# Semaphore bookkeeping for the output store buffer and for reuse of the shared PSUM pair before each input transpose

A Trainium2 kernel in raw Bass, reviewed for correctness before it was run.

## The reference

~~~python
import numpy as np
import jax
import jax.numpy as jnp
def _softmax(x, axis=-1):
    return jax.nn.softmax(x, axis=axis)
def _gelu(x):
    return jax.nn.gelu(x, approximate=True)
def _silu(x):
    return jax.nn.silu(x)
def _sigmoid(x):
    return jax.nn.sigmoid(x)
def _layernorm(x, axis=-1, eps=1e-05):
    m = jnp.mean(x, axis=axis, keepdims=True)
    v = jnp.var(x, axis=axis, keepdims=True)
    return (x - m) / jnp.sqrt(v + eps)
def _scatter_add(tgt, idx, src, axis=0):
    return tgt.at[idx].add(src)
def _segment_sum(src, seg, n):
    return jax.ops.segment_sum(src, seg, n)
kernel_name = 'mk_seq_postln_d1_jaxref_r4_719219'
def setup_inputs(seed: int=0):
    np.random.seed(seed)
    _w = jnp.asarray
    def _L0_attn_setup():
        import jax, jax.numpy as jnp
        import numpy as np
        D_MODEL, D_STATE, DT_RANK = (256, 16, 64)
        B_SZ, T_LEN = (2, 512)
        key = jax.random.key(seed)
        k1, k2, k3, k4 = jax.random.split(key, 4)
        x = jax.random.normal(k1, (B_SZ, T_LEN, D_MODEL), dtype=jnp.float32)
        W_xproj = jax.random.normal(k2, (DT_RANK + 2 * D_STATE, D_MODEL), dtype=jnp.float32) / np.sqrt(D_MODEL)
        W_dt = 0.01 * jax.random.normal(k3, (D_MODEL, DT_RANK), dtype=jnp.float32)
        b_dt = jax.random.uniform(k4, (D_MODEL,), dtype=jnp.float32, minval=-np.log(D_STATE), maxval=np.log(D_STATE))
        A_log = jnp.log(jnp.arange(1, D_STATE + 1, dtype=jnp.float32))[None, :].repeat(D_MODEL, axis=0)
        Dp = jnp.ones((D_MODEL,), dtype=jnp.float32)
        return {'x': x, 'W_xproj': W_xproj, 'W_dt': W_dt, 'b_dt': b_dt, 'A_log': A_log, 'Dp': Dp}
    _L0_attn_in = _L0_attn_setup()
    def _L0_ffn_setup():
        import jax, jax.numpy as jnp
        import numpy as np
        DIM = 256
        HIDDEN = 768
        SCALE = 1.0 / 127.0
        def _dequant(w_int, dtype):
            return w_int.astype(dtype) * jnp.asarray(SCALE, dtype)
        key = jax.random.key(seed)
        k_x, k_g, k_u, k_d = jax.random.split(key, 4)
        x = jax.random.normal(k_x, (4, 512, DIM), dtype=jnp.float32)
        w_gate = jax.random.randint(k_g, (HIDDEN, DIM), -127, 128, dtype=jnp.int32)
        w_up = jax.random.randint(k_u, (HIDDEN, DIM), -127, 128, dtype=jnp.int32)
        w_down = jax.random.randint(k_d, (DIM, HIDDEN), -127, 128, dtype=jnp.int32)
        return {'x': x, 'w_gate': w_gate, 'w_up': w_up, 'w_down': w_down}
    _L0_ffn_in = _L0_ffn_setup()
    _d = {'L0_attn_x': _L0_attn_in['x'], 'L0_attn_W_xproj': _L0_attn_in['W_xproj'], 'L0_attn_W_dt': _L0_attn_in['W_dt'], 'L0_attn_b_dt': _L0_attn_in['b_dt'], 'L0_attn_A_log': _L0_attn_in['A_log'], 'L0_attn_Dp': _L0_attn_in['Dp'], 'L0_ffn_w_gate': _L0_ffn_in['w_gate'], 'L0_ffn_w_up': _L0_ffn_in['w_up'], 'L0_ffn_w_down': _L0_ffn_in['w_down']}
    _x0 = _d['L0_attn_x']
    _d['L0_attn_x'] = jax.random.normal(jax.random.fold_in(jax.random.key(seed), 1), (16, 1024, 256), dtype=_x0.dtype)
    del _x0
    return _d
def reference(L0_attn_x, L0_attn_W_xproj, L0_attn_W_dt, L0_attn_b_dt, L0_attn_A_log, L0_attn_Dp, L0_ffn_w_gate, L0_ffn_w_up, L0_ffn_w_down):
    def _L0_attn_ref(x, W_xproj, W_dt, b_dt, A_log, Dp):
        import jax, jax.numpy as jnp
        import numpy as np
        D_MODEL, D_STATE, DT_RANK = (256, 16, 64)
        B_SZ, T_LEN = (2, 512)
        dt_rank = W_dt.shape[1]
        d_s = A_log.shape[1]
        xz = jnp.einsum('btd,pd->btp', x, W_xproj)
        dt_raw = xz[..., :dt_rank]
        Bm = xz[..., dt_rank:dt_rank + d_s]
        Cm = xz[..., dt_rank + d_s:]
        dt = jax.nn.softplus(jnp.einsum('btr,dr->btd', dt_raw, W_dt) + b_dt)
        A = -jnp.exp(A_log)
        dA = jnp.exp(dt[..., None] * A)
        dBx = dt[..., None] * Bm[:, :, None, :] * x[..., None]
        def step(h, inp):
            dA_t, dBx_t, C_t = inp
            h = dA_t * h + dBx_t
            y = jnp.einsum('bds,bs->bd', h, C_t)
            return (h, y)
        h0 = jnp.zeros((x.shape[0], x.shape[2], d_s), dtype=x.dtype)
        _, ys = jax.lax.scan(step, h0, (dA.transpose(1, 0, 2, 3), dBx.transpose(1, 0, 2, 3), Cm.transpose(1, 0, 2)))
        out = ys.transpose(1, 0, 2)
        return out + Dp * x
    def _L0_ffn_ref(x, w_gate, w_up, w_down):
        import jax, jax.numpy as jnp
        import numpy as np
        DIM = 256
        HIDDEN = 768
        SCALE = 1.0 / 127.0
        def _dequant(w_int, dtype):
            return w_int.astype(dtype) * jnp.asarray(SCALE, dtype)
        wg = _dequant(w_gate, x.dtype)
        wu = _dequant(w_up, x.dtype)
        wd = _dequant(w_down, x.dtype)
        gate = jnp.einsum('bsd,hd->bsh', x, wg)
        up = jnp.einsum('bsd,hd->bsh', x, wu)
        h = jax.nn.silu(gate) * up
        return jnp.einsum('bsh,dh->bsd', h, wd)
    x = L0_attn_x
    x = _layernorm(x + _L0_attn_ref(x, L0_attn_W_xproj, L0_attn_W_dt, L0_attn_b_dt, L0_attn_A_log, L0_attn_Dp), axis=-1)
    x = _layernorm(x + _L0_ffn_ref(x, L0_ffn_w_gate, L0_ffn_w_up, L0_ffn_w_down), axis=-1)
    return x
_drawn_inputs = setup_inputs
def setup_inputs(seed=0):
    import zlib
    import numpy as np
    out = dict(_drawn_inputs(seed))
    spreads = {'L0_attn_Dp': (1.0, 0.2)}
    factors = {}
    for name, (base, spread) in spreads.items():
        noise = np.random.default_rng([zlib.crc32(name.encode()), seed]).standard_normal(out[name].shape)
        drawn = base * np.exp(spread * noise) if base else spread * noise
        out[name] = jnp.asarray(drawn.astype(out[name].dtype))
    for name, factor in factors.items():
        out[name] = (out[name] * factor).astype(out[name].dtype)
    return out
~~~

## The kernel before

This version passed the check below.

~~~python
from contextlib import ExitStack
import concourse.bass as bass
from concourse import mybir
P = 128
F32 = mybir.dt.float32
BF16 = mybir.dt.bfloat16
F16 = mybir.dt.float16
I32 = mybir.dt.int32
ALU = mybir.AluOpType
ACT = mybir.ActivationFunctionType
T = 512
EPS = 1e-5
QUANT = 127.0
X1_SCALE = 2.0 ** 11
H_SCALE = 2.0 ** -1
POOL_STATES = (0, 2, 4, 6, 8, 10, 12, 14)
B_AHEAD = 2
Y_LAG = 2
def mamba_ffn_block(nc, x, w_xproj, w_dt, b_dt, a_log, d_skip, w_gate, w_up, w_down, out):
    BATCH, SEQ, D = x.shape
    N = a_log.shape[1]
    R = w_dt.shape[1]
    HID = w_gate.shape[0]
    DH = D // P
    NH = HID // P
    TT = T // P
    CHUNKS = BATCH * SEQ // T
    BC = 2 * N
    assert DH == 2 and SEQ == 2 * T and CHUNKS >= 4 and N == 16 and NH == 6 and R == 64 and BC == 32
    NP = len(POOL_STATES)
    ND = N - NP
    assert NP % 2 == 0
    x_chunks = x.rearrange("b (h k p) d -> (b h) p k d", p=P, k=TT)
    out_chunks = out.rearrange("b (h k p) d -> (b h) p k d", p=P, k=TT)
    with ExitStack() as ctx:
        def sb(name, shape, dt):
            return ctx.enter_context(nc.sbuf_tensor(name, shape, dt))
        def ps(name, shape):
            return ctx.enter_context(nc.psum_tensor(name, shape, F32))
        def sem(name):
            return ctx.enter_context(nc.semaphore(name))
        ident = sb("ident", [P, P], F32)
        selector = sb("selector", [3 * BC, BC, P], BF16)
        neg_a = sb("neg_a", [P, DH, N], F32)
        a_raw = sb("a_raw", [P, DH, N], F32)
        skip_raw = sb("skip_raw", [P, DH], F32)
        skip1 = sb("skip1", [P, DH], F32)
        skip_diag = sb("skip_diag", [P, DH, P], F32)
        w_xproj_rows = sb("w_xproj_rows", [R + BC, D], F32)
        w_dt_rows = sb("w_dt_rows", [P, DH, R], F32)
        wt_rank = sb("wt_rank", [P, DH, R], F32)
        wt_bc = sb("wt_bc", [P, DH, 3 * BC], F32)
        wt_dt = sb("wt_dt", [R + 1, DH, P], F32)
        w_int = sb("w_int", [P, 3, NH * D], I32)
        w_float = sb("w_float", [P, 3, NH * D], F32)
        wt_gate = sb("wt_gate", [P, DH, HID], F16)
        wt_up = sb("wt_up", [P, DH, HID], F16)
        wt_down = sb("wt_down", [P, NH, D], F16)
        eps_tile = sb("eps_tile", [P, TT], F32)
        neg_half = sb("neg_half", [P, TT], F32)
        neg_one = sb("neg_one", [P, TT], F32)
        x_in = sb("x_in", [P, TT, D], F32)
        x_t = sb("x_t", [P, 2, DH, T], F32)
        rank_t = sb("rank_t", [R + 1, T], F32)
        bc_parts = sb("bc_parts", [3 * BC, 2, T], BF16)
        bc_rest = sb("bc_rest", [3 * BC, T], F32)
        bc_mid = sb("bc_mid", [BC, T], BF16)
        sp_abs = sb("sp_abs", [P, DH, T], F32)
        sp_exp = sb("sp_exp", [P, DH, T], F32)
        sp_log = sb("sp_log", [P, DH, T], F32)
        dt = sb("dt", [P, 2, DH, T], F32)
        u = sb("u", [P, 2, DH, T], F32)
        b_bc = sb("b_bc", [P, 2, T], F32)
        c_bc = sb("c_bc", [P, 2, T], F32)
        ub = sb("ub", [P, 4, DH, T], F32)
        h = sb("h", [P, 4, DH, T], F32)
        h_carry = sb("h_carry", [P, N, DH], F32)
        z = sb("z", [P, DH, T], F32)
        x1 = sb("x1", [P, TT, D], F32)
        x1_t = sb("x1_t", [P, 2, DH, T], F16)
        tanh_g = sb("tanh_g", [P, T], F32)
        silu_g = sb("silu_g", [P, T], F32)
        hid = sb("hid", [P, 2, T], F32)
        hid16 = sb("hid16", [P, 2, NH, T], F16)
        res = sb("res", [P, TT, D], F32)
        res_n = sb("res_n", [P, TT, D], F32)
        stats = sb("stats", [P, 2, TT, 6], F32)
        mean_var = sb("mean_var", [P, 2, TT, 2], F32)
        var_eps = sb("var_eps", [P, 2, TT], F32)
        rstd = sb("rstd", [P, 2, TT], F32)
        neg_mean = sb("neg_mean", [P, 2, TT], F32)
        shift = sb("shift", [P, 2, TT], F32)
        p_da = ps("p_da", [P, DH, T])
        p_y = ps("p_y", [P, DH, T])
        p_b = ps("p_b", [P, T])
        p_c = ps("p_c", [P, T])
        p_m = ps("p_m", [P, 2, T])
        p_m_flat = p_m[:, :, :].rearrange("p a t -> p (a t)")
        p_m_tok = p_m[:, :, :].rearrange("p a (k d) -> p (a k) d", d=D)
        s_small_in = sem("s_small_in")
        s_w_in = sem("s_w_in")
        s_x_in = sem("s_x_in")
        s_out = sem("s_out")
        s_fill = sem("s_fill")
        s_const = sem("s_const")
        s_ones = sem("s_ones")
        s_wfloat = sem("s_wfloat")
        s_wt_ps = sem("s_wt_ps")
        s_wt = sem("s_wt")
        s_a_exp = sem("s_a_exp")
        s_neg_a = sem("s_neg_a")
        s_skip1 = sem("s_skip1")
        s_skip_diag = sem("s_skip_diag")
        s_xt_ps = sem("s_xt_ps")
        s_xt = sem("s_xt")
        s_proj_ps = sem("s_proj_ps")
        s_part1 = sem("s_part1")
        s_rank = sem("s_rank")
        s_rest = sem("s_rest")
        s_part2 = sem("s_part2")
        s_parts = sem("s_parts")
        s_dt_ps = sem("s_dt_ps")
        s_sp_abs = sem("s_sp_abs")
        s_sp_exp = sem("s_sp_exp")
        s_sp_log = sem("s_sp_log")
        s_dt = sem("s_dt")
        s_u = sem("s_u")
        s_b_ps = sem("s_b_ps")
        s_b = sem("s_b")
        s_ub = sem("s_ub")
        s_da = sem("s_da")
        s_scan = sem("s_scan")
        s_carry = sem("s_carry")
        s_c_ps = sem("s_c_ps")
        s_c = sem("s_c")
        s_hc_dve = sem("s_hc_dve")
        s_hc_pool = sem("s_hc_pool")
        s_y = sem("s_y")
        s_z = sem("s_z")
        s_zt_ps = sem("s_zt_ps")
        s_stats = sem("s_stats")
        s_mean = sem("s_mean")
        s_ln_a = sem("s_ln_a")
        s_ln_b = sem("s_ln_b")
        s_ln = sem("s_ln")
        s_x1 = sem("s_x1")
        s_x1t_ps = sem("s_x1t_ps")
        s_x1_hi = sem("s_x1_hi")
        s_x1_lo = sem("s_x1_lo")
        s_gu_ps = sem("s_gu_ps")
        s_tanh = sem("s_tanh")
        s_silu = sem("s_silu")
        s_hid = sem("s_hid")
        s_hid_hi = sem("s_hid_hi")
        s_hid_lo = sem("s_hid_lo")
        s_o_ps = sem("s_o_ps")
        s_res = sem("s_res")
        s_out_ready = sem("s_out_ready")
        block = ctx.enter_context(nc.Block())
        def wait(eng, s, value):
            if not isinstance(value, int) or value > 0:
                eng.wait_ge(s, value)
        def units(c, s):
            return N * c + (s + 1)
        def wait_hc(eng, c, s):
            if s in POOL_STATES:
                wait(eng, s_hc_pool, NP * c + (POOL_STATES.index(s) + 1))
            else:
                wait(eng, s_hc_dve, ND * c + (sum(q not in POOL_STATES for q in range(s)) + 1))
        def wait_c_read(eng, c, s):
            if s in POOL_STATES:
                wait(eng, s_c, NP * c + (POOL_STATES.index(s) + 1))
            else:
                wait_hc(eng, c, s)
        def unit_at(c, s, k, par):
            if s + k < 0:
                return c - 1, s + k + N, 1 - par
            if s + k >= N:
                return c + 1, s + k - N, 1 - par
            return c, s + k, par
        def over_chunks(eng, step):
            step(0, 0, 0, False, True, True)
            with eng.Fori(0, CHUNKS // 2 - 1) as i:
                step(2 * i + 1, 1, i, True, True, True)
                step(2 * i + 2, 0, i + 1, True, True, True)
            step(CHUNKS - 1, 1, CHUNKS // 2 - 1, True, True, False)
            step(CHUNKS, 0, CHUNKS // 2, True, False, False)
        SMALL_LOADS = 6
        @block.sync
        def _(sp):
            sp.dma_start(x_in[:, :, :], x_chunks[0]).then_inc(s_x_in, 16)
            sp.dma_start(w_xproj_rows[:, :], w_xproj).then_inc(s_small_in, 16)
            sp.dma_start(w_dt_rows[:, :, :], w_dt.rearrange("(h p) r -> p h r", p=P)).then_inc(s_small_in, 16)
            sp.dma_start(wt_dt[R:R + 1, :, :],
                         b_dt.rearrange("(a h p) -> a h p", a=1, p=P)).then_inc(s_small_in, 16)
            sp.dma_start(a_raw[:, :, :], a_log.rearrange("(h p) n -> p h n", p=P)).then_inc(s_small_in, 16)
            for q in range(DH):
                sp.dma_start(skip_raw[:, q:q + 1],
                             d_skip[q * P:(q + 1) * P].rearrange("(p a) -> p a", a=1)).then_inc(s_small_in, 16)
            sp.dma_start(w_int[:, 0, :].rearrange("p (j d) -> p j d", d=D),
                         w_gate.rearrange("(j p) d -> p j d", p=P)).then_inc(s_w_in, 16)
            sp.dma_start(w_int[:, 1, :].rearrange("p (j d) -> p j d", d=D),
                         w_up.rearrange("(j p) d -> p j d", p=P)).then_inc(s_w_in, 16)
            sp.dma_start(w_int[:, 2, :].rearrange("p (q f) -> p q f", q=DH),
                         w_down.rearrange("(q p) f -> p q f", p=P)).then_inc(s_w_in, 16)
            wait(sp, s_xt_ps, 1)
            sp.dma_start(x_in[:, :, :], x_chunks[1]).then_inc(s_x_in, 16)
            def store(c):
                wait(sp, s_out_ready, c + 1)
                sp.dma_start(out_chunks[bass.ds(c, 1)].rearrange("a p k d -> (a p) k d"),
                             res_n[:, :, :]).then_inc(s_out, 16)
            def load(c):
                wait(sp, s_xt_ps, c)
                sp.dma_start(x_in[:, :, :],
                             x_chunks[bass.ds(c, 1)].rearrange("a p k d -> (a p) k d")).then_inc(s_x_in, 16)
            with sp.Fori(0, CHUNKS - 2) as i:
                load(i + 2)
                store(i)
            store(CHUNKS - 2)
            store(CHUNKS - 1)
            sp.wait_ge(s_out, 16 * CHUNKS)
        @block.gpsimd
        def _(pool):
            nc.gpsimd.memset(ident[:, :], 0.0).then_inc(s_fill, 1)
            nc.gpsimd.memset(selector[:, :, :], 0.0).then_inc(s_fill, 1)
            nc.gpsimd.memset(eps_tile[:, :], EPS)
            nc.gpsimd.memset(neg_half[:, :], -0.5)
            nc.gpsimd.memset(neg_one[:, :], -1.0)
            pool.wait_ge(s_fill, 2)
            nc.gpsimd.affine_select(out=ident[:, :], in_=ident[:, :], compare_op=ALU.not_equal, fill=1.0,
                                    base=0, pattern=[[-1, P]], channel_multiplier=1).then_inc(s_const, 1)
            for part in range(3):
                pool.wait_ge(s_const, part + 1)
                nc.gpsimd.affine_select(out=selector[:, :, :], in_=selector[:, :, :], compare_op=ALU.not_equal,
                                        fill=1.0, base=-BC * part, pattern=[[-1, BC], [0, P]],
                                        channel_multiplier=1).then_inc(s_const, 1)
            def third_part(c, par):
                wait(pool, s_part2, 2 * (c + 1))
                nc.gpsimd.tensor_tensor(bc_parts[0:BC, par, :], bc_rest[0:BC, :], bc_mid[:, :],
                                        ALU.subtract).then_inc(s_parts, 1)
            def u_of(c, par):
                wait(pool, s_dt, c + 1)
                nc.gpsimd.tensor_tensor(u[:, par, :, :], dt[:, par, :, :], x_t[:, par, :, :],
                                        ALU.mult).then_inc(s_u, 1)
            def times_b(c, s, par):
                wait(pool, s_u, c + 1)
                wait(pool, s_b, units(c, s))
                wait(pool, s_scan, 2 * units(c, s) - 2 * 4)
                nc.gpsimd.tensor_tensor(ub[:, s % 4, :, :], u[:, par, :, :],
                                        b_bc[:, s % 2:s % 2 + 1, :].broadcast_to([P, DH, T]),
                                        ALU.mult).then_inc(s_ub, 1)
            def times_c(c, s, par, batch):
                i = POOL_STATES.index(s)
                wait(pool, s_c, NP * c + (i + 1))
                wait(pool, s_scan, 2 * units(c, s))
                if par == 0:
                    wait(pool, s_carry, units(batch, s))
                nc.gpsimd.tensor_tensor(h[:, s % 4, :, :], h[:, s % 4, :, :],
                                        c_bc[:, i % 2:i % 2 + 1, :].broadcast_to([P, DH, T]),
                                        ALU.mult).then_inc(s_hc_pool, 1)
            def norm_scalars(k, done, count):
                wait(pool, s_mean, count)
                nc.gpsimd.tensor_tensor(var_eps[:, k, :], mean_var[:, k, :, 1], eps_tile[:, :],
                                        ALU.add).then_inc(s_ln_a, 1)
                nc.gpsimd.tensor_tensor(neg_mean[:, k, :], mean_var[:, k, :, 0], neg_one[:, :],
                                        ALU.mult).then_inc(s_ln_a, 1)
                wait(pool, s_ln_a, 2 * count)
                nc.gpsimd.tensor_tensor(rstd[:, k, :], var_eps[:, k, :], neg_half[:, :],
                                        ALU.pow).then_inc(s_ln_b, 1)
                wait(pool, s_ln_b, count)
                nc.gpsimd.tensor_tensor(shift[:, k, :], neg_mean[:, k, :], rstd[:, k, :],
                                        ALU.mult).then_inc(s_ln, 1)
            def low_half(c, j):
                wait(pool, s_hid_hi, NH * c + (j + 1))
                nc.gpsimd.tensor_tensor(hid16[:, 1, j, :], hid[:, j % 2, :], hid16[:, 0, j, :],
                                        ALU.subtract).then_inc(s_hid_lo, 1)
            third_part(0, 0)
            u_of(0, 0)
            for s in range(B_AHEAD):
                times_b(0, s, 0)
            def step(c, par, batch, prev, core, nxt):
                for s in range(N):
                    if core:
                        ca, sa, pa = unit_at(c, s, B_AHEAD, par)
                        if sa >= B_AHEAD or nxt:
                            times_b(ca, sa, pa)
                    if prev and s == 3:
                        norm_scalars(0, s_ln, 2 * (c - 1) + 1)
                    if prev and s == 15:
                        norm_scalars(1, s_ln, 2 * (c - 1) + 2)
                    if nxt and s == 3:
                        third_part(c + 1, 1 - par)
                    if nxt and s == 6:
                        u_of(c + 1, 1 - par)
                    if prev and 8 <= s < 8 + NH:
                        low_half(c - 1, s - 8)
                    cb, sb_, pb = unit_at(c, s, -1, par)
                    if (core and s > 0 or prev and s == 0) and sb_ in POOL_STATES:
                        times_c(cb, sb_, pb, batch)
            over_chunks(pool, step)
        @block.scalar
        def _(act):
            act.wait_ge(s_small_in, 16 * SMALL_LOADS)
            nc.scalar.activation(neg_a[:, :, :], a_raw[:, :, :], ACT.Exp).then_inc(s_a_exp, 1)
            act.wait_ge(s_wt_ps, 1)
            nc.scalar.copy(wt_rank[:, :, :], p_m[:, 0, 0:DH * (R + BC)].rearrange(
                "p (q r) -> p q r", q=DH)[:, :, 0:R]).then_inc(s_wt, 1)
            for part in range(3):
                nc.scalar.copy(wt_bc[:, :, part * BC:(part + 1) * BC],
                               p_m[:, 0, 0:DH * (R + BC)].rearrange(
                                   "p (q r) -> p q r", q=DH)[:, :, R:R + BC]).then_inc(s_wt, 1)
            nc.scalar.copy(wt_dt[0:R, :, :], p_m[0:R, 1, 0:DH * P].rearrange(
                "p (q r) -> p q r", q=DH)).then_inc(s_wt, 1)
            act.wait_ge(s_neg_a, 1)
            act.wait_ge(s_skip1, 1)
            act.wait_ge(s_const, 1)
            for q in range(DH):
                nc.scalar.mul(skip_diag[:, q, :], ident[:, :], skip1[:, q:q + 1]).then_inc(s_skip_diag, 1)
            dsts = ([wt_gate[:, q, :] for q in range(DH)] + [wt_up[:, q, :] for q in range(DH)]
                    + [wt_down[:, 3 * q:3 * q + 3, :].rearrange("p j d -> p (j d)") for q in range(2)])
            for n, dst in enumerate(dsts):
                act.wait_ge(s_wt_ps, n + 2)
                nc.scalar.copy(dst, p_m_flat[:, 0:HID]).then_inc(s_wt, 1)
            def x_out(c, par):
                wait(act, s_xt_ps, c + 1)
                nc.scalar.copy(x_t[:, par, :, :], p_m[:, :, :]).then_inc(s_xt, 1)
            def proj_out(c, par):
                wait(act, s_proj_ps, c + 1)
                nc.scalar.copy(rank_t[0:R, :], p_m[0:R, 1, :]).then_inc(s_rank, 1)
                nc.scalar.copy(bc_parts[:, par, :], p_m[0:3 * BC, 0, :]).then_inc(s_part1, 1)
            def second_parts(c, par):
                wait(act, s_rest, c + 1)
                nc.scalar.copy(bc_parts[BC:2 * BC, par, :], bc_rest[BC:2 * BC, :]).then_inc(s_part2, 1)
                nc.scalar.copy(bc_mid[:, :], bc_rest[0:BC, :]).then_inc(s_part2, 1)
            def softplus(c):
                wait(act, s_dt_ps, c + 1)
                nc.scalar.activation(sp_abs[:, :, :], p_m[:, :, :], ACT.Abs).then_inc(s_sp_abs, 1)
                wait(act, s_sp_abs, c + 1)
                nc.scalar.activation(sp_exp[:, :, :], sp_abs[:, :, :], ACT.Exp, scale=-1.0).then_inc(s_sp_exp, 1)
                wait(act, s_sp_exp, c + 1)
                nc.scalar.activation(sp_log[:, :, :], sp_exp[:, :, :], ACT.Ln, bias=1.0).then_inc(s_sp_log, 1)
            def b_out(c, s):
                wait(act, s_b_ps, units(c, s))
                wait(act, s_ub, units(c, s) - 2)
                nc.scalar.copy(b_bc[:, s % 2, :], p_b[:, :]).then_inc(s_b, 1)
            def c_out(c, s):
                i = POOL_STATES.index(s)
                wait(act, s_c_ps, units(c, s))
                wait(act, s_hc_pool, NP * c + (i + 1) - 2)
                nc.scalar.copy(c_bc[:, i % 2, :], p_c[:, :]).then_inc(s_c, 1)
            def decay(c, s, par, q):
                wait(act, s_dt, c + 1)
                wait(act, s_scan, 2 * units(c, s) - 2 + q - 1)
                nc.scalar.activation(p_da[:, q, :], dt[:, par, q, :], ACT.Exp,
                                     scale=neg_a[:, q, s:s + 1]).then_inc(s_da, 1)
            def z_out(c):
                wait(act, s_y, N * (c + 1))
                nc.scalar.copy(z[:, :, :], p_y[:, :, :]).then_inc(s_z, 1)
            def norm1(c):
                wait(act, s_zt_ps, c + 1)
                wait(act, s_ln, 2 * c + 1)
                for k in range(TT):
                    nc.scalar.activation(x1[:, k, :], p_m_tok[:, k, :], ACT.Identity, bias=shift[:, 0, k:k + 1],
                                         scale=rstd[:, 0, k:k + 1]).then_inc(s_x1, 1)
            def x1_high(c):
                wait(act, s_x1t_ps, c + 1)
                nc.scalar.mul(x1_t[:, 0, :, :], p_m[:, :, :], X1_SCALE).then_inc(s_x1_hi, 1)
            def tanh_of(c, j):
                wait(act, s_gu_ps, NH * c + (j + 1))
                nc.scalar.activation(tanh_g[:, :], p_m[:, 0, :], ACT.Tanh,
                                     scale=0.5 / (QUANT * X1_SCALE)).then_inc(s_tanh, 1)
            def high_half(c, j):
                wait(act, s_hid, NH * c + (j + 1))
                nc.scalar.copy(hid16[:, 0, j, :], hid[:, j % 2, :]).then_inc(s_hid_hi, 1)
            def norm2(c):
                wait(act, s_ln, 2 * c + 2)
                wait(act, s_res, 2 * (c + 1))
                wait(act, s_out, 16 * c)
                for k in range(TT):
                    ins = nc.scalar.activation(res_n[:, k, :], res[:, k, :], ACT.Identity,
                                               bias=shift[:, 1, k:k + 1], scale=rstd[:, 1, k:k + 1])
                ins.then_inc(s_out_ready, 1)
            x_out(0, 0)
            proj_out(0, 0)
            second_parts(0, 0)
            softplus(0)
            for s in range(B_AHEAD):
                b_out(0, s)
            for q in range(DH):
                decay(0, 0, 0, q)
            def step(c, par, batch, prev, core, nxt):
                for s in range(N):
                    cb, sb_, _ = unit_at(c, s, -1, par)
                    if (core and s > 0 or prev and s == 0) and sb_ in POOL_STATES:
                        c_out(cb, sb_)
                    if core:
                        ca, sa, _ = unit_at(c, s, B_AHEAD, par)
                        if sa >= B_AHEAD or nxt:
                            b_out(ca, sa)
                        ce, se, pe_ = unit_at(c, s, 1, par)
                        if se > 0 or nxt:
                            for q in range(DH):
                                decay(ce, se, pe_, q)
                    if nxt and s == 0:
                        x_out(c + 1, 1 - par)
                    if prev and s == 1:
                        z_out(c - 1)
                    if nxt and s == 1:
                        proj_out(c + 1, 1 - par)
                    if nxt and s == 2:
                        second_parts(c + 1, 1 - par)
                    if prev and s == 3:
                        norm1(c - 1)
                    if prev and s == 4:
                        x1_high(c - 1)
                    if nxt and s == 5:
                        softplus(c + 1)
                    if prev and 7 <= s < 7 + NH:
                        high_half(c - 1, s - 7)
                    if prev and 6 <= s < 6 + NH:
                        tanh_of(c - 1, s - 6)
                    if prev and s == 15:
                        norm2(c - 1)
            over_chunks(act, step)
        @block.vector
        def _(dve):
            nc.vector.memset(rank_t[R:R + 1, :], 1.0).then_inc(s_ones, 1)
            dve.wait_ge(s_a_exp, 1)
            nc.vector.tensor_scalar_mul(neg_a[:, :, :], neg_a[:, :, :], -1.0).then_inc(s_neg_a, 1)
            nc.vector.tensor_scalar_add(skip1[:, :], skip_raw[:, :], 1.0).then_inc(s_skip1, 1)
            dve.wait_ge(s_w_in, 16 * 3)
            for n in range(3):
                nc.vector.tensor_copy(w_float[:, n, :], w_int[:, n, :]).then_inc(s_wfloat, 1)
            def rest(c, par):
                wait(dve, s_proj_ps, c + 1)
                wait(dve, s_part1, c + 1)
                nc.vector.tensor_tensor(bc_rest[:, :], p_m[0:3 * BC, 0, :], bc_parts[:, par, :],
                                        ALU.subtract).then_inc(s_rest, 1)
            def dt_of(c, par):
                wait(dve, s_sp_log, c + 1)
                nc.vector.scalar_tensor_tensor(dt[:, par, :, :], p_m[:, :, :], 0.0, sp_log[:, :, :],
                                               ALU.max, ALU.add).then_inc(s_dt, 1)
            def scan(c, s, par, batch, q):
                wait(dve, s_da, 2 * units(c, s) - 1 + q)
                if q == 0:
                    wait(dve, s_ub, units(c, s))
                    wait(dve, s_y, units(c, s) - 4)
                if par == 0:
                    initial = 0.0
                else:
                    initial = h_carry[:, s, q:q + 1]
                    if q == 0:
                        wait(dve, s_carry, units(batch, s))
                nc.vector.tensor_tensor_scan(h[:, s % 4, q, :], p_da[:, q, :], ub[:, s % 4, q, :], initial,
                                             ALU.mult, ALU.add).then_inc(s_scan, 1)
            def carry(c, s):
                wait(dve, s_scan, 2 * units(c, s))
                nc.vector.tensor_copy(h_carry[:, s, :], h[:, s % 4, :, T - 1]).then_inc(s_carry, 1)
            def times_c(c, s, par, batch):
                wait(dve, s_c_ps, units(c, s))
                wait(dve, s_scan, 2 * units(c, s))
                if par == 0:
                    wait(dve, s_carry, units(batch, s))
                nc.vector.tensor_tensor(h[:, s % 4, :, :], h[:, s % 4, :, :],
                                        p_c[:, :].rearrange("p (a t) -> p a t", a=1).broadcast_to([P, DH, T]),
                                        ALU.mult).then_inc(s_hc_dve, 1)
            def norm_stats(k, src):
                for t in range(TT):
                    nc.vector.bn_stats(stats[:, k, t, :], src[:, t, :]).then_inc(s_stats, 1)
            def norm_mean(k):
                for t in range(TT):
                    ins = nc.vector.bn_aggr(mean_var[:, k, t, :], stats[:, k, t, :])
                ins.then_inc(s_mean, 1)
            def x1_low(c):
                wait(dve, s_x1_hi, c + 1)
                nc.vector.scalar_tensor_tensor(x1_t[:, 1, :, :], p_m[:, :, :], X1_SCALE, x1_t[:, 0, :, :],
                                               ALU.mult, ALU.subtract).then_inc(s_x1_lo, 1)
            def silu_of(c, j):
                wait(dve, s_tanh, NH * c + (j + 1))
                nc.vector.scalar_tensor_tensor(silu_g[:, :], tanh_g[:, :], 1.0, p_m[:, 0, :],
                                               ALU.add, ALU.mult).then_inc(s_silu, 1)
            def hidden(c, j):
                wait(dve, s_silu, NH * c + (j + 1))
                if j >= 2:
                    wait(dve, s_hid_lo, NH * c + (j - 1))
                nc.vector.scalar_tensor_tensor(hid[:, j % 2, :], p_m[:, 1, :],
                                               H_SCALE / (2.0 * QUANT * QUANT * X1_SCALE * X1_SCALE),
                                               silu_g[:, :], ALU.mult, ALU.mult).then_inc(s_hid, 1)
            def residual(c):
                for a in range(2):
                    wait(dve, s_o_ps, 2 * c + (a + 1))
                    nc.vector.scalar_tensor_tensor(
                        res[:, 2 * a:2 * a + 2, :], p_m_tok[:, 2 * a:2 * a + 2, :], 1.0 / (QUANT * H_SCALE),
                        x1[:, 2 * a:2 * a + 2, :], ALU.mult, ALU.add).then_inc(s_res, 1)
            rest(0, 0)
            dt_of(0, 0)
            def step(c, par, batch, prev, core, nxt):
                for s in range(N):
                    if nxt and s == 2:
                        rest(c + 1, 1 - par)
                    if prev and s == 3:
                        wait(dve, s_zt_ps, c)
                        norm_stats(0, p_m_tok)
                    if prev and s == 5:
                        x1_low(c - 1)
                    if nxt and s == 6:
                        dt_of(c + 1, 1 - par)
                    if prev and s == 15:
                        residual(c - 1)
                    if core:
                        scan(c, s, par, batch, 0)
                    cb, sb_, pb = unit_at(c, s, -1, par)
                    last_unit = core and s > 0 or prev and s == 0
                    if last_unit and pb == 0:
                        carry(cb, sb_)
                    if prev and s == 15:
                        wait(dve, s_res, 2 * c)
                        norm_stats(1, res)
                    if prev and s in (3, 15):
                        wait(dve, s_stats, TT * (2 * (c - 1) + (1 if s == 3 else 2)))
                    if core:
                        scan(c, s, par, batch, 1)
                    if prev and s in (3, 15):
                        norm_mean(0 if s == 3 else 1)
                    if prev and 7 <= s < 7 + NH:
                        silu_of(c - 1, s - 7)
                    if last_unit and sb_ not in POOL_STATES:
                        times_c(cb, sb_, pb, batch)
                    if prev and 7 <= s < 7 + NH:
                        hidden(c - 1, s - 7)
            over_chunks(dve, step)
        @block.tensor
        def _(pe):
            pe.wait_ge(s_const, 4)
            pe.wait_ge(s_small_in, 16 * SMALL_LOADS)
            for q in range(DH):
                nc.tensor.transpose(p_m[:, 0, q * (R + BC):(q + 1) * (R + BC)],
                                    w_xproj_rows[:, q * P:(q + 1) * P], ident[0:R + BC, 0:R + BC])
            for q in range(DH):
                ins = nc.tensor.transpose(p_m[0:R, 1, q * P:(q + 1) * P], w_dt_rows[:, q, :], ident[:, :])
            ins.then_inc(s_wt_ps, 1)
            pe.wait_ge(s_wt, 5)
            w_tiles = [w_float[:, n, :].rearrange("p (j d) -> p j d", d=D) for n in range(2)]
            w_down_tiles = w_float[:, 2, :].rearrange("p (q f) -> p q f", q=DH)
            pe.wait_ge(s_wfloat, 3)
            for n in range(4):
                if n:
                    pe.wait_ge(s_wt, 5 + n)
                for j in range(NH):
                    ins = nc.tensor.transpose(p_m_flat[:, j * P:(j + 1) * P],
                                              w_tiles[n // DH][:, j, (n % DH) * P:(n % DH + 1) * P], ident[:, :])
                ins.then_inc(s_wt_ps, 1)
            for n in range(2):
                pe.wait_ge(s_wt, 9 + n)
                for j in range(3):
                    for q in range(DH):
                        ins = nc.tensor.transpose(
                            p_m_flat[:, (DH * j + q) * P:(DH * j + q + 1) * P],
                            w_down_tiles[:, q, (3 * n + j) * P:(3 * n + j + 1) * P], ident[:, :])
                ins.then_inc(s_wt_ps, 1)
            pe.wait_ge(s_wt, 11)
            def x_transposed(c):
                wait(pe, s_x_in, 16 * (c + 1))
                wait(pe, s_dt, c)
                wait(pe, s_res, 2 * (c - 2))
                for q in range(DH):
                    for k in range(TT):
                        ins = nc.tensor.transpose(p_m[:, q, k * P:(k + 1) * P],
                                                  x_in[:, k, q * P:(q + 1) * P], ident[:, :])
                ins.then_inc(s_xt_ps, 1)
            def project(c, par):
                wait(pe, s_xt, c + 1)
                for q in range(DH):
                    nc.tensor.matmul(p_m[0:R, 1, :], wt_rank[:, q, :], x_t[:, par, q, :],
                                     start=(q == 0), stop=(q == DH - 1))
                for q in range(DH):
                    ins = nc.tensor.matmul(p_m[0:3 * BC, 0, :], wt_bc[:, q, :], x_t[:, par, q, :],
                                           start=(q == 0), stop=(q == DH - 1))
                ins.then_inc(s_proj_ps, 1)
            def project_dt(c):
                wait(pe, s_rank, c + 1)
                wait(pe, s_rest, c + 1)
                for q in range(DH):
                    ins = nc.tensor.matmul(p_m[:, q, :], wt_dt[:, q, :], rank_t[:, :], start=True, stop=True)
                ins.then_inc(s_dt_ps, 1)
            def broadcast_b(c, s, par):
                wait(pe, s_parts, c + 1)
                wait(pe, s_b, units(c, s) - 1)
                nc.tensor.matmul(p_b[:, :], selector[:, s, :], bc_parts[:, par, :],
                                 start=True, stop=True).then_inc(s_b_ps, 1)
            def broadcast_c(c, s, par):
                cb, sb_, _ = unit_at(c, s, -1, par)
                if not (isinstance(cb, int) and cb < 0):
                    wait_c_read(pe, cb, sb_)
                nc.tensor.matmul(p_c[:, :], selector[:, N + s, :], bc_parts[:, par, :],
                                 start=True, stop=True).then_inc(s_c_ps, 1)
            def sum_states(c, s, par):
                if s == 0:
                    wait(pe, s_z, c)
                    for q in range(DH):
                        nc.tensor.matmul(p_y[:, q, :], skip_diag[:, q, :], x_t[:, par, q, :],
                                         start=True, stop=False)
                wait_hc(pe, c, s)
                for q in range(DH):
                    ins = nc.tensor.matmul(p_y[:, q, :], ident[:, :], h[:, s % 4, q, :],
                                           start=False, stop=(s == N - 1))
                ins.then_inc(s_y, 1)
            def z_transposed(c):
                wait(pe, s_z, c + 1)
                for k in range(TT):
                    for q in range(DH):
                        ins = nc.tensor.transpose(p_m_tok[:, k, q * P:(q + 1) * P],
                                                  z[:, q, k * P:(k + 1) * P], ident[:, :])
                ins.then_inc(s_zt_ps, 1)
            def x1_transposed(c):
                wait(pe, s_x1, TT * (c + 1))
                for q in range(DH):
                    for k in range(TT):
                        ins = nc.tensor.transpose(p_m[:, q, k * P:(k + 1) * P],
                                                  x1[:, k, q * P:(q + 1) * P], ident[:, :])
                ins.then_inc(s_x1t_ps, 1)
            def gate_up(c, j):
                if j == 0:
                    wait(pe, s_x1_lo, c + 1)
                else:
                    wait(pe, s_hid, NH * c + j)
                for a, w in enumerate((wt_gate, wt_up)):
                    for n in range(2 * DH):
                        ins = nc.tensor.matmul(p_m[:, a, :], w[:, n % DH, j * P:(j + 1) * P],
                                               x1_t[:, n // DH, n % DH, :],
                                               start=(n == 0), stop=(n == 2 * DH - 1))
                ins.then_inc(s_gu_ps, 1)
            def down(c):
                wait(pe, s_hid_lo, NH * (c + 1))
                for k in range(TT):
                    for n in range(2 * NH):
                        ins = nc.tensor.matmul(p_m_tok[:, k, :], hid16[:, n // NH, n % NH, k * P:(k + 1) * P],
                                               wt_down[:, n % NH, :], start=(n == 0), stop=(n == 2 * NH - 1))
                    if k % 2:
                        ins.then_inc(s_o_ps, 1)
            x_transposed(0)
            project(0, 0)
            pe.wait_ge(s_ones, 1)
            project_dt(0)
            for s in range(B_AHEAD):
                broadcast_b(0, s, 0)
            def step(c, par, batch, prev, core, nxt):
                for s in range(N):
                    cy, sy, py = unit_at(c, s, -Y_LAG, par)
                    if core and s >= Y_LAG or prev and s < Y_LAG:
                        sum_states(cy, sy, py)
                    if core:
                        ca, sa, pa = unit_at(c, s, B_AHEAD, par)
                        if sa >= B_AHEAD or nxt:
                            broadcast_b(ca, sa, pa)
                        broadcast_c(c, s, par)
                    if nxt and s == 0:
                        x_transposed(c + 1)
                    if nxt and s == 1:
                        project(c + 1, 1 - par)
                    if prev and s == 2:
                        if nxt:
                            wait(pe, s_rank, c + 2)
                            wait(pe, s_rest, c + 2)
                        z_transposed(c - 1)
                    if prev and s == 4:
                        x1_transposed(c - 1)
                    if nxt and s == 5:
                        if prev:
                            wait(pe, s_x1_lo, c)
                        project_dt(c + 1)
                    if prev and 6 <= s < 6 + NH:
                        if nxt and s == 6:
                            wait(pe, s_dt, c + 2)
                        gate_up(c - 1, s - 6)
                    if prev and s == 14:
                        down(c - 1)
            over_chunks(pe, step)
_INS = ['L0_attn_x', 'L0_attn_W_xproj', 'L0_attn_W_dt', 'L0_attn_b_dt', 'L0_attn_A_log', 'L0_attn_Dp',
        'L0_ffn_w_gate', 'L0_ffn_w_up', 'L0_ffn_w_down']
def kernel(**inputs):
    import numpy as _np
    import concourse.bacc as _bacc
    from concourse import mybir as _mybir
    from concourse.bass_utils import run_bass_kernel_spmd as _run
    nc = _bacc.Bacc("TRN2", target_bir_lowering=False, num_devices=1)
    arrays, args = {}, []
    for name in _INS:
        a = _np.ascontiguousarray(inputs[name])
        arrays[f"in_{name}"] = a
        args.append(nc.dram_tensor(f"in_{name}", a.shape, _mybir.dt.from_np(a.dtype), kind="ExternalInput").ap())
    out = nc.dram_tensor("out_x", inputs['L0_attn_x'].shape, _mybir.dt.float32, kind="ExternalOutput").ap()
    mamba_ffn_block(nc, *args, out)
    r = _run(nc, [arrays], core_ids=[0])
    return r.results[0]["out_x"]
~~~

## The change

The edit gives the output semaphore `s_out` one store's worth of credit at the start. `norm2(c)` then waits for a positive multiple of 16 on every chunk, including the first, and the closing wait is raised to match. For the reuse of `p_m`, `x_transposed(c)` drops its two waits on `s_dt` and `s_res`. One wait on `s_scan` for the end of chunk `c - 2` replaces them, since the vector engine issues those scans after the other two operations. Chunk 1 has no finished scan chunk to lean on, so it keeps an explicit `s_dt` wait.

~~~diff
--- before.py
+++ after.py
@@ -187,8 +187,9 @@
             step(CHUNKS, 0, CHUNKS // 2, True, False, False)
         SMALL_LOADS = 6
         @block.sync
         def _(sp):
+            sp.sem_inc(s_out, 16)
             sp.dma_start(x_in[:, :, :], x_chunks[0]).then_inc(s_x_in, 16)
             sp.dma_start(w_xproj_rows[:, :], w_xproj).then_inc(s_small_in, 16)
             sp.dma_start(w_dt_rows[:, :, :], w_dt.rearrange("(h p) r -> p h r", p=P)).then_inc(s_small_in, 16)
             sp.dma_start(wt_dt[R:R + 1, :, :],
@@ -217,9 +218,9 @@
                 load(i + 2)
                 store(i)
             store(CHUNKS - 2)
             store(CHUNKS - 1)
-            sp.wait_ge(s_out, 16 * CHUNKS)
+            sp.wait_ge(s_out, 16 * (CHUNKS + 1))
         @block.gpsimd
         def _(pool):
             nc.gpsimd.memset(ident[:, :], 0.0).then_inc(s_fill, 1)
             nc.gpsimd.memset(selector[:, :, :], 0.0).then_inc(s_fill, 1)
@@ -374,9 +375,9 @@
                 nc.scalar.copy(hid16[:, 0, j, :], hid[:, j % 2, :]).then_inc(s_hid_hi, 1)
             def norm2(c):
                 wait(act, s_ln, 2 * c + 2)
                 wait(act, s_res, 2 * (c + 1))
-                wait(act, s_out, 16 * c)
+                wait(act, s_out, 16 * (c + 1))
                 for k in range(TT):
                     ins = nc.scalar.activation(res_n[:, k, :], res[:, k, :], ACT.Identity,
                                                bias=shift[:, 1, k:k + 1], scale=rstd[:, 1, k:k + 1])
                 ins.then_inc(s_out_ready, 1)
@@ -560,10 +561,11 @@
                 ins.then_inc(s_wt_ps, 1)
             pe.wait_ge(s_wt, 11)
             def x_transposed(c):
                 wait(pe, s_x_in, 16 * (c + 1))
-                wait(pe, s_dt, c)
-                wait(pe, s_res, 2 * (c - 2))
+                wait(pe, s_scan, 2 * N * (c - 1))
+                if isinstance(c, int) and c == 1:
+                    wait(pe, s_dt, 1)
                 for q in range(DH):
                     for k in range(TT):
                         ins = nc.tensor.transpose(p_m[:, q, k * P:(k + 1) * P],
                                                   x_in[:, k, q * P:(q + 1) * P], ident[:, :])
~~~

## The check

The check is the build for the chip, then a run in the instruction-level simulator with its race detector on. The run must end, and the outputs must be finite and agree with the reference within bounds. The ways it can end:

A. it passes
B. a data race: two accesses to the same memory (SBUF, PSUM or DRAM) that nothing orders, a PSUM bank conflict among them
C. a semaphore race: a wait that different increments can meet, or an increment or clear that is not ordered with a wait and can change what the wait sees
D. deadlock or hang: instructions wait on each other for ever, whether the build finds the cycle, the simulator stops, or the run times out
E. NaN or inf turns up in an output or on the way
F. wrong values: finite, but they differ from the reference by more than the check allows
G. a read of memory that was never written or still holds another tile's data, or an access out of bounds
H. the build refuses the kernel: no space, an operand or instruction that the hardware rules do not allow, or a check of the builder such as low-precision accumulation
I. the chip stops the program with an error

## The review, before the run

**`p_m` before `x_transposed(c)`, in step c-1 at s=0.**
- The last users of `p_m` that the dropped waits covered are `residual(c-3)` (DVE, step c-2, s=15) and `dt_of(c-1)` (DVE, step c-2, s=6).
- Each state adds two to `s_scan`, so `2 * N * (c - 1)` means every scan of chunks 0 to c-2, including `scan(c-2, 15, q=1)`. No later scan can count early, because DVE issues the scans in order.

**Residual.** In step c-2 at s=15, DVE runs `residual`, then scan 0, then `wait(dve, s_res, 2 * c)`, then scan 1. The last counted scan therefore starts after both residual halves have completed. The order rests on a semaphore, not only on queue order. The first case is c=3, with `residual(0)` in step 1.

**Softplus result.** `u_of(c-1)` on the Pool queue waits for `s_dt >= c` at s=6. The same queue issues `times_b(c-2, 15)` at s=13, and `scan(c-2, 15, 0)` waits for its `s_ub`. So `dt_of(c-1)` precedes the last scan through real waits. This also covers c=2, where step 0 has no `gate_up` and so PE never ran `wait(pe, s_dt, c + 2)`.

**Edges.**
- c=0 gives -32, and the helper skips it.
- c=1 gives 0, which is also skipped. It arrives as a Python int from `step(0, ...)`, so the branch runs `wait(pe, s_dt, 1)`, which protects `dt_of(0)`.
- c=2 arrives symbolically from the loop with 64i+32, which is 32 at i=0.

**Other buffers that leaned on the old waits.**
- `sp_log`: ACT runs `decay(c-1, 0)`, which waits for `s_dt >= c`, before `softplus(c)`.
- `x_t`: PE has already issued its own reads, and `u_of(c-2)` precedes the scans of c-2.
- `x1` and `hid16` are ordered by DVE waits the edit does not touch.

**Deadlock.** `broadcast_c(c-1, 0)` comes just before `x_transposed(c)` on PE. It already waits for `times_c(c-2, 15)`, which itself waits for all the scans of chunk c-2. The new wait is met on arrival and adds no cycle.

**`s_out` counts.**
- SP adds 16, then 32 stores add 16 each: 16 + 512 = 528 = `16 * (CHUNKS + 1)`.
- `norm2(0)` waits for 16, which is the credit alone, because `store(0)` needs `s_out_ready` from `norm2(0)`.
- `norm2(c)` waits for 16(c+1), the credit plus stores 0 to c-1.
- `store(c)` cannot start before `norm2(c)`, so 16(c+1) is the highest value reachable at that wait. Every increment is needed, and partial DMA increments cannot stand in for one another.
- Only one store is in flight at a time, so `res_n` is safe.
- `sem_inc` comes first in the SP program, ahead of every store on the same engine.

**Least trusted place.** `sp.sem_inc(s_out, 16)` mixes a sequencer increment with DMA increments. The Trainium skill page "DMA: Bandwidth & Descriptors" advises a dedicated DMA semaphore that is zero at its first DMA use, and here it is 16. The same page describes completion as additive increments, so the offset should do no harm by itself. A builder or detector that enforces the advice, or that rejects a non-DMA increment of 16, would refuse it. Nothing in the code shows such a check. The increment is ordered before every DMA that uses the semaphore.

**Data.** No operand, shape, dtype, matmul flag or arithmetic changes, so values and initialisation stay as in the passing version. The largest wait value on `s_out`, 528, is below the 1024 that `s_scan` already reaches.

Chances: A 79%, B 3%, C 7%, D 2%, E 0.5%, F 0.5%, G 0.5%, H 6.5%, I 1%.

Forecast: A

## The result

The version passed the check.

## Which parts matter

Each of these was run through the same check:

- the change without its part at lines 221 to 221 (from `sp.wait_ge(s_out, 16 * CHUNKS)`) of the kernel before: failed with a semaphore race ("SemaphoreRace: The program ends on core 0 but no engine of the core is ordered after these semaphore increments. Wait for each on core 0 before the program ends (a plain Pool drain also waits for Pool's own DMAs): /   semaphore $103 s_out: SP (I-91) (incremented it to 528)")
- the change without its part at lines 378 to 378 (from `wait(act, s_out, 16 * c)`) of the kernel before: failed with a data race ("RaceCondition: Single-core race (core 0) / WRITE(res_n) without proper synchronization with prior op READ(res_n) that updates s_out to 496, but this WRITE only waited on s_out >= 480. The prior op is SDMA packets on HWDGE queue of SP (qSPDynamicHW) engines 0,1,2,3,4,5,6,7,8,9,10,11,12,13,14,15 (#70 on engine 0). / Prior Instruction I-85 :  SP DMACopy out=[dt.float32@out_x_set:R[SP_tmp_83][[256, 128], [32768, 4], [1, 256]], R64[SP_bcreg1_lo:SP_bcreg1_hi]] in=[dt.float32@res_n_set:[[1024, 128], [256, 4], [1, 256]], R64[SP_bcreg1_lo:SP_bcreg1_hi]] queue=qSP")
- the change without its part at lines 564 to 565 (from `wait(pe, s_dt, c)`) of the kernel before: passed the check

## Why

**The `s_out` credit.** With BATCH 16, SEQ 1024 and T 512, CHUNKS is 32. `sp.sem_inc(s_out, 16)` comes first in the SP program, and each of the 32 stores then adds 16. After `store(k)` the count is 16(k+2), so it ends at 528.

`norm2(c)` writes `res_n`, so it must follow the read of it by `store(c - 1)`, which brings the count to 16(c+1). That is the value in `wait(act, s_out, 16 * (c + 1))`. `store(c)` waits for `s_out_ready` at c+1, which `norm2(c)` raises, so the count cannot go past 16(c+1) while `norm2(c)` waits. Only one store is in flight at a time, so a later store's partial increments cannot fill in for an earlier one.

Two runs show that both waits on `s_out` must move with the credit.
- With the wait in `norm2` left at `16 * c`, the credit meets one store's share. The report names it: the write "only waited on s_out >= 480", while the read "updates s_out to 496". 480 is 16·30, so the writer is `norm2(30)`. 496 is 16·(29+2), so the read is `store(29)`.
- With the closing wait left at `16 * CHUNKS`, which is 512, the credit and 31 stores satisfy it. The last store's increment is then unordered at the end, and the report says "incremented it to 528".

The third slip was not run: leaving out the credit alone. In code order, ACT would wait for 16 in `norm2(0)` before its activations. SP's `store(0)` supplies that 16 only after its own wait on `s_out_ready`, which those activations raise. Neither could go on.

**`p_m` before `x_transposed(c)`, c of 2 or more.** The DVE readers that the dropped waits covered are `dt_of(c-1)` and, from c=3, `residual(c-3)`. The new wait asks for all 32(c-1) scan increments of chunks 0 to c-2.
- The last of these is `scan(c-2, 15, q=1)`. DVE issues it after `wait(dve, s_res, 2 * c)`, which in that step covers `residual(c-3)`.
- `u_of(c-1)` waits for `s_dt` at c. Pool issues it before `times_b(c-2, 15)`, whose `s_ub` the scan of state 15 needs.

The new line is also implied by one already there. `broadcast_c(c-1, 0)`, issued just before on PE, waits for `times_c(c-2, 15)`. That DVE multiply itself waits for `s_scan` at 32(c-1). So the wait adds no dependency and cannot close a cycle.

**Chunk 1.** Here the `s_scan` value is 0 and is skipped, and `broadcast_c(0, 0)` has no predecessor to wait for. `wait(pe, s_dt, 1)` is then the only line that keeps the transposes off `p_m` while `dt_of(0)` reads it. Without it a data race should follow; not run.

**What stays open.** The run with the old `s_dt` and `s_res` waits put back also passed. Either pair is enough, and no run shows that the new pair is needed. The runs do not show why the race report picked `norm2(30)` rather than an earlier chunk.

## On a chip

The Trainium skill page "DMA: Bandwidth & Descriptors" says a DMA semaphore must be 0 at its first DMA use, and `s_out` stands at 16 when the first store is issued. The build and simulator accepted this; nothing shown settles it for a run on a chip.

## The review in hindsight

The forecast was right. For `s_out`, the deciding step was the count that "16(c+1) is the highest value reachable at that wait. Every increment is needed". The failed run at 480 against 496 bears it out from the other side, and the one at 528 bears out the review's closing sum. For `p_m`, the review carried both dropped waits through real semaphore waits, `s_res` on DVE and `s_dt` through Pool, and did not rest on queue order alone.

The place named least trusted, a non-DMA increment of 16 on a DMA semaphore, was accepted by the build and the race detector, as the review judged likelier.

One remark stopped short. Under deadlock it says the new wait "is met on arrival". It did not add that the `s_scan` line therefore orders nothing new for c of 2 or more, so that only the `s_dt` line for chunk 1 carries weight.

## What to carry to other kernels

When a semaphore is given a head start, shift every wait on it by the same amount, the closing wait included. On a semaphore that DMAs increment, a head start goes against the rule named under On a chip, and a pass in the simulator does not clear it for a chip. The runs here show a data race from one wait left behind and a semaphore race from the other. For each wait, compare its value both with the increment it must follow and with the highest count reachable at that point. When a wait is swapped for one on another semaphore, trace a chain of waits from each dropped condition to the new one, and treat the first trips, where the new value is zero, on their own.
